# A change to a kernel

A Trainium2 kernel in Tile for eight cores. Each change is traced through the code before it is run; then its result is given, and at the end why.

## The inputs

From the reference program:

~~~python
kernel_name = 'mk_decoder_preln_d1_seqx_r8_fc4bb7'
~~~

The reference program's inputs, by name, type and shape, before any split over the cores:

~~~text
x: bfloat16 [32, 128, 128]
ctx_1024: bfloat16 [32, 77, 128]
L0_attn_Wq: bfloat16 [128, 128]
L0_attn_bq: bfloat16 [128]
L0_attn_Wk: bfloat16 [128, 128]
L0_attn_bk: bfloat16 [128]
L0_attn_Wv: bfloat16 [128, 128]
L0_attn_bv: bfloat16 [128]
L0_attn_Wo: bfloat16 [128, 128]
L0_attn_bo: bfloat16 [128]
L0_attn_m: bfloat16 [16]
L0_xattn_fm_w: bfloat16 [8, 8]
L0_xattn_fm_b: bfloat16 [8]
L0_xattn_fc_w: bfloat16 [128, 256]
L0_xattn_fc_b: bfloat16 [128]
L0_ffn_router_w: bfloat16 [16, 128]
L0_ffn_gate_up_proj: bfloat16 [16, 128, 256]
L0_ffn_down_proj: bfloat16 [16, 128, 128]
L0_ffn_shared_gate_w: bfloat16 [512, 128]
L0_ffn_shared_up_w: bfloat16 [512, 128]
L0_ffn_shared_down_w: bfloat16 [128, 512]
~~~

## The kernel

This version passes the check below. Lines that stand in the diff are not repeated here, as marked.

~~~python
from concourse import mybir
import concourse.bass as bass
AF = mybir.ActivationFunctionType
ALU = mybir.AluOpType
DT = mybir.dt
AX = mybir.AxisListType
F32, F16, BF16 = DT.float32, DT.float16, DT.bfloat16
B, T, D, H, K = 4, 128, 128, 16, 77
# ... lines 9 to 14 stand in the diff
def fv(ap, dims, off=0):
    return bass.AP(ap.tensor, ap.offset + off, [ap.ap[0]] + [list(d) for d in dims])
def kernel(tc, ins, outs):
    nc = tc.nc
    ins = {k: v[:] for k, v in ins.items()}
    x, ctxi = ins["x"], ins["ctx_1024"]
    V, S, P, G = nc.vector, nc.scalar, nc.tensor, nc.gpsimd
    out = outs[0][:]
    with tc.sbuf_pool(name="cst", bufs=1) as cp, tc.sbuf_pool(name="wk", bufs=1) as wp, \
# ... lines 24 to 33 stand in the diff
        brow = ct([1, 3 * D], BF16, "brow")
        cx = ct([K, B, D], BF16, "cx")
        fmw = ct([8, 8], BF16, "fmw")
        fmb = ct([1, 8], BF16, "fmb")
        mrow = ct([1, H], BF16, "mrow")
        wo = ct([128, D], BF16, "wo")
        bo = ct([1, D], BF16, "bo")
        fcb = ct([1, D], BF16, "fcb")
        fcw = ct([128, 256], BF16, "fcw")
        rwt = ct([16, D], BF16, "rwt")
        sgw = ct([128, 4, D], BF16, "sgw")
        suw = ct([128, 4, D], BF16, "suw")
        sdw = ct([128, 4 * D], BF16, "sdw")
        wgu = ct([128, 16, 256], BF16, "wgu")
        wdn = ct([128, 16, 128], BF16, "wdn")
        dma = nc.sync.dma_start
        xr = x.rearrange("b t f -> t b f")
        dma(out=xt[0][:], in_=xr[:, 0:2, :])
        dma(out=xt[1][:], in_=xr[:, 2:4, :])
        for i, n in enumerate(("q", "k", "v")):
            nc.scalar.dma_start(out=wqkv[:, i * D:(i + 1) * D], in_=ins[f"L0_attn_W{n}"])
        for i, n in enumerate(("q", "k", "v")):
            dma(out=brow[:, i * D:(i + 1) * D], in_=ins[f"L0_attn_b{n}"].unsqueeze(0))
        dma(out=fmw[:], in_=ins["L0_xattn_fm_w"])
        dma(out=fmb[:], in_=ins["L0_xattn_fm_b"].unsqueeze(0))
        dma(out=mrow[:], in_=ins["L0_attn_m"].unsqueeze(0))
        dma(out=wo[:], in_=ins["L0_attn_Wo"])
        dma(out=cx[:], in_=ctxi.rearrange("b t f -> t b f"))
        dma(out=bo[:], in_=ins["L0_attn_bo"].unsqueeze(0))
        dma(out=fcb[:], in_=ins["L0_xattn_fc_b"].unsqueeze(0))
        dma(out=fcw[:], in_=ins["L0_xattn_fc_w"])
        dma(out=rwt[:], in_=ins["L0_ffn_router_w"])
        dma(out=sgw[:], in_=ins["L0_ffn_shared_gate_w"].rearrange("(c p) h -> p c h", p=128))
        dma(out=suw[:], in_=ins["L0_ffn_shared_up_w"].rearrange("(c p) h -> p c h", p=128))
# ... lines 68 to 77 stand in the diff
        idh = ct([128, 128], F16, "idh")
        V.tensor_copy(idh[:], identf[:])
# ... lines 80 to 127 stand in the diff
            nm = ct([1, H], F32, "nm")
            V.tensor_scalar(nm[:], mrow[:], -1.0, None, ALU.mult)
            am = ct([1, H], F32, "am")
            V.tensor_tensor(am[:], nm[:], mrow[:], ALU.min)
            S.activation(em[:], am[:], AF.Exp)
            e1 = ct([1, H], F32, "e1")
            V.tensor_scalar(e1[:], em[:], 1.0, None, ALU.add)
            r1 = ct([1, H], F32, "r1")
            V.reciprocal(r1[:], e1[:])
            pos = ct([1, H], F32, "pos")
            V.tensor_scalar(pos[:], mrow[:], 0.0, None, ALU.is_ge)
            om = ct([1, H], F32, "om")
            V.tensor_tensor(om[:], pos[:], em[:], ALU.max)
            sg = ct([1, H], F32, "sgm")
            V.tensor_tensor(sg[:], om[:], r1[:], ALU.mult)
            sm3 = ct([1, H], F32, "sm3")
            S.activation(sm3[:], sg[:], AF.Exp, scale=-lnn)
            scp = pm()
            P.matmul(scp[:, :H], ones32[0:1, :], sm3[:], start=True, stop=True)
            hs8 = ct([128, H], F32, "hs8")
            V.tensor_tensor(hs8[:], scp[:, :H], hm8[:], ALU.mult)
            V.tensor_copy(maskS[:], fv(hs8[:], [(1, 16), (0, 8)]))
        def prep_fm():
            fwp = pm((128, 1024), BF16)
            P.transpose(fwp[:8, :8], fmw[:], idb[:8, :8])
            fwT = ct([8, 16], BF16, "fwT")
            V.tensor_copy(fwT[:, 0:8], fwp[:8, :8])
            V.tensor_scalar(fwT[:, 8:16], fwp[:8, :8], -1.0, None, ALU.mult)
            rep = ct([8, 128], BF16, "rep")
            G.tensor_copy(fv(rep[:], [(8, 16), (1, 8)]), fv(idb[:8, :8], [(0, 16), (1, 8)]))
            brf = ct([1, 16], F32, "brf")
            G.tensor_copy(brf[:, 0:8], fmb[:])
            G.tensor_scalar(brf[:, 8:16], fmb[:], -1.0, None, ALU.mult)
            G.tensor_copy(browf[:], fv(brf[:], [(0, 16), (1, 16)]))
            wfp = pm()
            P.matmul(wfp[:, :16], rep[:], fwT[:], start=True, stop=True)
            wfs = ct([128, 16], F32, "wfs")
            V.tensor_copy(wfs[:], wfp[:, :16])
            V.tensor_tensor(wf[:], fv(wfs[:], [(0, 16), (1, 16)]), fv(hm8[:], [(1, 16), (0, 16)]), ALU.mult)
            bcp = pm()
            P.matmul(bcp[:, :1], browf[:, 0:8, :].rearrange("p h e -> p (h e)"), onesr[:, 0:1], start=True, stop=True)
            V.tensor_scalar(bcol[:], bcp[:, :1], -SH, None, ALU.add)
        def prep_cxT():
            tp = pa((128, 1024), BF16)
            for b in range(B):
                P.transpose(tp[:, b * 78:b * 78 + 77], cx[:, b, :], idb[:K, :K])
            V.tensor_copy(cxT[:], fv(tp[:], [(78, 4), (1, 77)]))
        def prep_k(g):
# ... lines 176 to 185 stand in the diff
                     skip_group_check=True)
            for j in range(2):
                b = b2 * 2 + j
                P.matmul(vp[:K, j * 256:(j + 1) * 256], cxT[:, b, :], wf2, start=False, stop=(j == 1),
                         skip_group_check=True)
            S.activation(vf[b2][:, :, :, 0:16], vp[:K, :].rearrange("p (b h e) -> p b h e", b=2, h=16),
                         AF.Exp, bias=mSH[:K, :])
        def prep_fcT():
            tp = pa((128, 1024), BF16)
            for c in range(2):
                P.transpose(tp[:, c * 128:(c + 1) * 128], fcw[:, c * 128:(c + 1) * 128], idb[:])
            P.transpose(tp[:, 256:272], rwt[:], idb[:16, :16])
            V.tensor_copy(fcT[:].rearrange("p c f -> p (c f)"), tp[:, 0:256])
            V.tensor_copy(rw[:], tp[:, 256:272])
        def prep_sw(k):
            src, dst, sc = ((sgw[:].rearrange("p c h -> p (c h)"), sgT, 1.0),
                            (suw[:].rearrange("p c h -> p (c h)"), suT, 1.0), (sdw[:], sdT, 1.0))[k]
            tp = pa((128, 1024), BF16)
            for c in range(4):
                P.transpose(tp[:, c * 128:(c + 1) * 128], src[:, c * 128:(c + 1) * 128], idb[:])
            S.activation(dst[:].rearrange("p c f -> p (c f)"), tp[:, 0:512], AF.Copy, scale=sc)
        R = [ps.tile([128, 2, D], F32, name=f"R{h}", bufs=1)[:] for h in range(2)]
        def ln_stats(src, name):
            st = wt([128, 2, 6], F32, name + "st")
            mv = wt([128, 2, 2], F32, name + "mv")
            for j in range(2):
                V.bn_stats(st[:, j, :], src[:, j, :])
            for j in range(2):
                V.bn_aggr(mv[:, j, :], st[:, j, :])
            return mv
        def rs_pool(mv, name):
            ve = wt([128, 2], F32, name + "lv")
            V.tensor_scalar(ve[:], mv[:, :, 1], 1e-5, None, ALU.add)
            rs = wt([128, 2], F32, name + "rs")
            G.tensor_tensor(rs[:], ve[:], nh[:, :2], ALU.pow)
            return rs
        def ln_norm(src, mv, rs, name):
            xn = wt([128, 2, D], F16, name + "xn")
# ... lines 224 to 263 stand in the diff
            for st in range(2):
                t1 = wt([128, 64], F32, f"nt1{st}")
                V.scalar_tensor_tensor(t1[:], n2c[:], -0.5, rn, ALU.mult, ALU.mult)
                t2 = wt([128, 64], F32, f"nt2{st}")
                V.tensor_tensor(t2[:], t1[:], rn, ALU.mult)
                r2 = wt([128, 64], F32, f"nr{st}")
# ... lines 270 to 367 stand in the diff
        def xfc(b):
            oh = ohs[b]
            ot = pa((128, 1024), F16)
            for g in range(2):
                P.transpose(ot[:, g * 128:(g + 1) * 128], oh[:, g * 8:(g + 1) * 8, :].rearrange("p h e -> p (h e)"),
                            idh[:])
            oT = wt([128, 256], F16, "oT")
            S.activation(oT[:], ot[:, :256], AF.Copy)
# ... lines 376 to 388 stand in the diff
                         skip_group_check=True)
            lgv = lg[:, :32].rearrange("p (b e) -> p b e", e=16)
            mx = wt([128, 2], F32, "mx")
            V.tensor_reduce(mx[:], lgv, AX.X, ALU.max)
            th = wt([128, 2], F32, "th")
            S.activation(th[:], mx[:], AF.Tanh, scale=0.5)
            oh1 = wt([128, 2, 16], F32, "oh1")
            V.tensor_tensor(oh1[:], lgv, fv(mx[:], [(1, 2), (0, 16)]), ALU.is_equal)
            ei = wt([128, 2, 16], F32, "ei")
            V.tensor_tensor(ei[:], oh1[:], fv(io[:], [(0, 2), (1, 16)]), ALU.mult)
            es = wt([128, 2], F16, "es")
            V.tensor_reduce(es[:], ei[:], AX.X, ALU.max)
            scr = wt([128, 2], F32, "scr")
            V.tensor_scalar(scr[:], th[:], 0.5, 0.5, ALU.mult, ALU.add)
# ... lines 403 to 474 stand in the diff
            with tc.collective(replica_groups=[list(range(8))], shared_outs=[every[:]], sems=1) as cc:
                (recv,) = cc.sems
                cc.remote_dma_broadcast_einops(every[:].rearrange("p r b f -> p r (b f)"),
                                               y[:].rearrange("p b f -> p (b f)"), remote_sem=recv,
                                               repeat="R p f -> S p R f")
                cc.wait_inc(recv, 16, acquire=[every[:]])
# ... lines 481 to 519 stand in the diff
~~~

## The check

Each version is built for the chip and then run in the instruction-level simulator with its race detector on. The run must end, and the outputs must be finite and agree with the reference within bounds. A version can fail by a data race, a semaphore race, a deadlock, NaN or inf, wrong values, a read of memory that it has not written, or a refusal by the build. The simulator fills memory that was never written with NaN and refuses most reads of bytes that still belong to an earlier tile. Tile gives a tile its slot at its first write; tiles of one tag take their slots in the order in which the code first writes them, while other ready work may be reordered; a deadlock over slots is found when the kernel is built.

## Change 1, to the kernel above

~~~diff
--- before.py
+++ after.py
@@ -9,6 +9,7 @@
 SHIFT_LN2 = 6
 SH = SHIFT_LN2 * 0.6931471805599453
 SSCALE = 2.0 ** (2 * SHIFT_LN2) / 128.0 ** 0.5
+OFFSET = 70.0
 def input_shard_spec():
     ax = ("core_a", "core_b", "hbm")
     return {"x": (ax, None, None), "ctx_1024": (ax, None, None)}
@@ -24,10 +25,18 @@
             tc.psum_pool(name="ps", bufs=1) as ps:
         def ct(shape, dt, name):
             return cp.tile(shape, dt, name=name)
+        sfx = [""]
+        kept = {}
+        def kt_(shape, dt, name):
+            if name not in kept:
+                kept[name] = ct(shape, dt, name)
+            return kept[name]
         def wt(shape, dt, name, bufs=2):
-            return wp.tile(shape, dt, name=name, bufs=bufs)
+            return wp.tile(shape, dt, name=name + sfx[0], bufs=1 if sfx[0] else bufs)
         def pa(shape=(128, 512), dt=F32):
-            return ps.tile(list(shape), dt, name="pa", bufs=6, tag="pa")
+            return ps.tile(list(shape), dt, name="pa", bufs=2, tag="pa")
+        def pp():
+            return ps.tile([128, 2, 512], F32, name="pp", bufs=2, tag="pp")
         pm = pa
         xt = [ct([128, 2, D], BF16, f"xt{h}") for h in range(2)]
         wqkv = ct([128, 3 * D], BF16, "wqkv")
@@ -68,10 +77,16 @@
         dma(out=sdw[:], in_=ins["L0_ffn_shared_down_w"])
         dma(out=wgu[:], in_=ins["L0_ffn_gate_up_proj"].rearrange("e h f -> h e f"))
         dma(out=wdn[:], in_=ins["L0_ffn_down_proj"].rearrange("e f h -> f e h"))
+        ones32 = ct([128, 128], F32, "ones32")
+        V.memset(ones32[:], 1.0)
         onesr = ct([1, 128], BF16, "onesr")
         V.memset(onesr[:], 1.0)
-        ones32 = ct([128, 128], F32, "ones32")
-        V.memset(ones32[:], 1.0)
+        nh = ct([128, 4], F32, "nh")
+        V.memset(nh[:], -0.5)
+        offc = ct([128, 1], F32, "offc")
+        V.memset(offc[:], OFFSET)
+        warm = ct([128, 1], F32, "warm")
+        S.activation(warm[:], nh[:, 0:1], AF.Exp)
         identf = ct([128, 128], F32, "identf")
         G.affine_select(out=identf[:], in_=ones32[:], compare_op=ALU.is_equal, fill=0.0, base=0,
                         pattern=[[-1, 128]], channel_multiplier=1)
@@ -80,48 +95,38 @@
         idb = ct([128, 128], BF16, "idb")
         V.tensor_copy(idb[:], identf[:])
         hm8 = ct([128, H], F32, "hm8")
-        G.affine_select(out=hm8[:], in_=ones32[:, :H], compare_op=ALU.is_ge, fill=0.0, base=0,
-                        pattern=[[-8, H]], channel_multiplier=1)
-        G.affine_select(out=hm8[:], in_=hm8[:], compare_op=ALU.is_ge, fill=0.0, base=7,
-                        pattern=[[8, H]], channel_multiplier=-1)
         par = ct([128, 2], F32, "par")
         par8 = ct([128, 2, 4], F32, "par8")
-        for pr in range(2):
-            G.affine_select(out=par8[:, pr, :], in_=ones32[:, :4], compare_op=ALU.is_ge, fill=0.0,
-                            base=-16 * pr, pattern=[[-32, 4]], channel_multiplier=1)
-            G.affine_select(out=par8[:, pr, :], in_=par8[:, pr, :], compare_op=ALU.is_ge, fill=0.0,
-                            base=16 * pr + 15, pattern=[[32, 4]], channel_multiplier=-1)
-        sel4 = ct([128, 4, 4], F32, "sel4")
-        G.affine_select(out=sel4[:], in_=fv(ones32[:], [(4, 4), (1, 4)]), compare_op=ALU.is_equal, fill=0.0, base=0,
-                        pattern=[[-1, 4], [-32, 4]], channel_multiplier=1)
-        nh = ct([128, 4], F32, "nh")
-        V.memset(nh[:], -0.5)
         io = ct([128, 16], F32, "io")
-        G.iota(io[:], pattern=[[-1, 16]], base=16, channel_multiplier=0, allow_small_or_imprecise_dtypes=True)
-        negm = [ct([128, 4, 32], F16, f"negm{j}") for j in range(4)]
-        for j in range(4):
-            G.memset(negm[j][:].rearrange("p i s -> p (i s)"), 0.0)
         mSH = ct([128, 1], F32, "mSH")
-        G.memset(mSH[:], -SH)
         vf = [ct([K, 2, H, 17], F16, f"vf{h}") for h in range(2)]
-        for h in range(2):
-            G.memset(vf[h][:].rearrange("p b h e -> p (b h e)"), 2.0 ** -SHIFT_LN2)
         wf = ct([128, H, 16], BF16, "wf")
         wf2 = wf[:].rearrange("p h e -> p (h e)")
         bcol = ct([128, 1], F32, "bcol")
         browf = ct([1, 16, 16], BF16, "browf")
         maskS = ct([128, H, 8], F32, "maskS")
+        kf = [ct([128, B, K], F16, f"kf{g}") for g in range(2)]
         kblk = [ct([128, B, 2, K], F16, f"kb{g}") for g in range(2)]
-        sel = ct([128, 4, K], F16, "sel")
-        sels = ct([128, 4], F32, "sels")
         cxT = ct([128, B, K], BF16, "cxT")
         fcT = ct([128, 2, D], BF16, "fcT")
         rw = ct([128, 16], BF16, "rw")
         sgT, suT, sdT = [ct([128, 4, D], BF16, n) for n in ("sgT", "suT", "sdT")]
+        def prep_pool():
+            G.affine_select(out=hm8[:], in_=ones32[:, :H], compare_op=ALU.is_ge, fill=0.0, base=0,
+                            pattern=[[-8, H]], channel_multiplier=1)
+            G.affine_select(out=hm8[:], in_=hm8[:], compare_op=ALU.is_ge, fill=0.0, base=7,
+                            pattern=[[8, H]], channel_multiplier=-1)
+            for pr in range(2):
+                G.affine_select(out=par8[:, pr, :], in_=ones32[:, :4], compare_op=ALU.is_ge, fill=0.0,
+                                base=-16 * pr, pattern=[[-32, 4]], channel_multiplier=1)
+                G.affine_select(out=par8[:, pr, :], in_=par8[:, pr, :], compare_op=ALU.is_ge, fill=0.0,
+                                base=16 * pr + 15, pattern=[[32, 4]], channel_multiplier=-1)
+            G.memset(mSH[:], -SH)
+            for h in range(2):
+                G.memset(vf[h][:].rearrange("p b h e -> p (b h e)"), 2.0 ** -SHIFT_LN2)
+            G.iota(io[:], pattern=[[-1, 16]], base=16, channel_multiplier=0, allow_small_or_imprecise_dtypes=True)
         def prep_par():
             V.tensor_reduce(par[:], par8[:], AX.X, ALU.add)
-            V.tensor_reduce(sels[:], sel4[:], AX.X, ALU.add)
-            V.tensor_copy(sel[:], fv(sels[:], [(1, 4), (0, K)]))
         def prep_scale():
             lnn = 4.852030263919617
             em = ct([1, H], F32, "em")
@@ -176,10 +181,14 @@
             kp = pa()
             P.matmul(kp[:, :B * K], wf2[:, g * 128:(g + 1) * 128], cxT[:].rearrange("p b k -> p (b k)"),
                      start=True, stop=True)
-            kf = ct([128, B, K], F16, f"kf{g}")
-            S.activation(kf[:].rearrange("p b k -> p (b k)"), kp[:, :B * K], AF.Exp, bias=bcol[:])
+            S.activation(kf[g][:].rearrange("p b k -> p (b k)"), kp[:, :B * K], AF.Exp, bias=bcol[:])
+        def prep_kd(g):
+            km = ct([128, B], F16, f"km{g}")
+            V.tensor_reduce(km[:], kf[g][:], AX.X, ALU.max)
+            kd = ct([128, B, K], F16, f"kd{g}")
+            V.tensor_tensor(kd[:], kf[g][:], fv(km[:], [(1, B), (0, K)]), ALU.subtract)
             for pr in range(2):
-                V.tensor_scalar(kblk[g][:, :, pr, :], kf[:], par[:, pr:pr + 1], None, ALU.mult)
+                V.tensor_scalar(kblk[g][:, :, pr, :], kd[:], par[:, pr:pr + 1], None, ALU.mult)
         def prep_v(b2):
             vp = pa()
             P.matmul(vp[:K, :], onesr[:, :K], fv(browf[:], [(0, 2), (1, 256)]), start=True, stop=False,
@@ -224,40 +233,42 @@
             for j in range(2):
                 V.tensor_scalar(xn[:, j, :], src[:, j, :], mv[:, j, 0:1], rs[:, j:j + 1], ALU.subtract, ALU.mult)
             return xn
-        def tposed(src, name, eng=None):
+        def tposed(src, name, eng=None, o=None):
             tp = pa((128, 1024), F16)
             for j in range(2):
                 P.transpose(tp[:, j * 128:(j + 1) * 128], src[:, j, :], idh[:])
-            o = wt([128, 256], F16, name)
+            if o is None:
+                o = wt([128, 256], F16, name)
             (eng or S.copy)(o[:], tp[:, :256])
             return o
         def act_copy(o, i, scale=1.0):
             S.activation(o, i, AF.Copy, scale=scale)
-        qks = [None, None]
+        qks, qTs, mms = {}, {}, {}
         def qk_bias(h):
-            qks[h] = [pa() for _ in range(2)]
-            for j in range(2):
-                P.matmul(qks[h][j][:, 0:384], onesr[:], brow[:], start=True, stop=False, skip_group_check=True)
-        def attn(h):
+            qks[h] = pp()
+            for j in range(2):
+                P.matmul(qks[h][:, j, 0:384], onesr[:], brow[:], start=True, stop=False, skip_group_check=True)
+        def at_norm(h):
             mv = ln_stats(xt[h], "l1")
-            rs = rs_pool(mv, "l1")
-            yield
-            xn = ln_norm(xt[h], mv, rs, "l1")
-            xnT = tposed(xn, "xnT", act_copy)
-            yield
+            return mv, rs_pool(mv, "l1")
+        def at_T(h, st):
+            xn = ln_norm(xt[h], st[0], st[1], "l1")
+            return tposed(xn, "xnT", act_copy)
+        n2s, vvs, qkhs = {}, {}, {}
+        def at_qkv(h, xnT):
             qk = qks[h]
+            for j in range(2):
+                P.matmul(qk[:, j, 0:384], xnT[:, j * 128:(j + 1) * 128], wqkv[:], start=False, stop=True,
+                         skip_group_check=True)
             sq = wt([128, 2, 256], F32, "sq")
-            vv = wt([128, 2, D], F16, "vv")
+            S.activation(sq[:], qk[:, :, 0:256], AF.Square)
+            n2s[h] = sq
+        def at_nrm(h):
+            sq = n2s[h]
             n2 = wt([128, 64], F32, "n2")
-            for j in range(2):
-                P.matmul(qk[j][:, 0:384], xnT[:, j * 128:(j + 1) * 128], wqkv[:], start=False, stop=True,
-                         skip_group_check=True)
-                S.activation(sq[:, j, :], qk[j][:, 0:256], AF.Square)
-                V.tensor_reduce(n2[:, 32 * j:32 * j + 32], sq[:, j, :].rearrange("p (h d) -> p h d", d=8), AX.X,
-                                ALU.add)
+            V.tensor_reduce(n2[:], sq[:].rearrange("p b (h d) -> p (b h) d", d=8), AX.X, ALU.add)
             n2c = wt([128, 64], F32, "n2c")
             V.tensor_scalar(n2c[:], n2[:], 1e-24, None, ALU.max)
-            yield
             yi = wt([128, 64], DT.int32, "yi")
             V.tensor_scalar(yi[:], n2c[:].bitcast(DT.int32), -0.5, 1597463007.0, ALU.mult, ALU.add)
             rn = yi[:].bitcast(F32)
@@ -270,98 +281,102 @@
                 V.scalar_tensor_tensor(r2[:], t2[:], 1.5, rn, ALU.add, ALU.mult)
                 rn = r2[:]
             qkh = wt([128, 2, 32, 8], F16, "qkh")
-            for j in range(2):
-                V.tensor_tensor(qkh[:, j, :, :], fv(qk[j][:], [(8, 32), (1, 8)]),
-                                fv(rn, [(1, 32), (0, 8)], off=32 * j), ALU.mult)
-                S.activation(vv[:, j, :], qk[j][:, 256:384], AF.Copy)
-            yield
-            qkf = qkh[:].rearrange("p b h d -> p b (h d)")
+            V.tensor_tensor(qkh[:], fv(qks[h][:], [(512, 2), (8, 32), (1, 8)]), fv(rn, [(32, 2), (1, 32), (0, 8)]),
+                            ALU.mult)
+            qkhs[h] = qkh
+        def at_vv(h):
+            vv = wt([128, 2, D], F16, "vv")
+            S.activation(vv[:], qks[h][:, :, 256:384], AF.Copy)
+            vvs[h] = vv
+        def at_S(h):
+            qkf = qkhs[h][:].rearrange("p b h d -> p b (h d)")
             stp = pa()
             for j in range(2):
-                P.matmul(stp[:, j * 128:(j + 1) * 128], vv[:, j, :], qkf[:, j, 128:256], start=True, stop=True)
-            qT = tposed(qkf[:, :, 0:128], "qT", act_copy)
+                P.matmul(stp[:, j * 128:(j + 1) * 128], vvs[h][:, j, :], qkf[:, j, 128:256], start=True, stop=True)
             stm = wt([128, 2, D], F16, "stm")
             V.tensor_tensor(stm[:], stp[:, :256].rearrange("p (b f) -> p b f", b=2), fv(maskS[:], [(0, 2), (1, 128)]),
                             ALU.mult)
-            yield
+            tp = pa((128, 1024), F16)
+            for j in range(2):
+                P.transpose(tp[:, j * 128:(j + 1) * 128], qkf[:, j, 0:128], idh[:])
+            qTs[h] = ct([128, 256], F16, f"qT{h}")
+            S.activation(qTs[h][:], tp[:, :256], AF.Copy)
+            return stm
+        def at_M(h, stm):
             mp = pa()
             for j in range(2):
                 P.matmul(mp[:, j * 128:(j + 1) * 128], stm[:, j, :], wo[:], start=True, stop=True)
-            mm = wt([128, 2, D], F16, "mm")
-            S.activation(mm[:].rearrange("p b f -> p (b f)"), mp[:, :256], AF.Copy)
-            for j in range(2):
-                P.matmul(R[h][:, j, :], qT[:, j * 128:(j + 1) * 128], mm[:, j, :], start=False, stop=True,
+            mms[h] = ct([128, 2, D], F16, f"mm{h}")
+            S.activation(mms[h][:].rearrange("p b f -> p (b f)"), mp[:, :256], AF.Copy)
+        def x_bo(dst, h):
+            P.matmul(dst, idb[:], xt[h][:], start=True, stop=False, skip_group_check=True)
+            P.matmul(dst, onesr[:], fv(bo[:], [(0, 2), (1, D)]), start=False, stop=False, skip_group_check=True)
+        def attn_add(dst, h):
+            for j in range(2):
+                P.matmul(dst[:, j, :], qTs[h][:, j * 128:(j + 1) * 128], mms[h][:, j, :], start=False, stop=True,
                          skip_group_check=True)
-            yield
-        def r_init():
-            for h in range(2):
-                P.matmul(R[h], idb[:], xt[h][:], start=True, stop=False, skip_group_check=True)
-                P.matmul(R[h], onesr[:], fv(bo[:], [(0, 2), (1, D)]), start=False, stop=False, skip_group_check=True)
-        qf = [None, None]
-        def ln2a(h):
-            mv = ln_stats(R[h], "l2")
-            rs = rs_pool(mv, "l2")
-            x1n = ln_norm(R[h], mv, rs, "l2")
+        def x_fcb(h):
             P.matmul(R[h], onesr[:], fv(fcb[:], [(0, 2), (1, D)]), start=False, stop=False, skip_group_check=True)
+        qf = {}
+        x1 = {}
+        def x1_init(h):
+            x1[h] = pp()[:, 0, 0:256].rearrange("p (b f) -> p b f", b=2)
+            x_bo(x1[h], h)
+        def x1_add(h):
+            attn_add(x1[h], h)
+        def ln2_a(h):
+            mv = ln_stats(x1[h], "l2")
+            return mv, rs_pool(mv, "l2")
+        def ln2_b(h, st):
+            x1n = ln_norm(x1[h], st[0], st[1], "l2")
             x1T = tposed(x1n, "x1T", act_copy)
             qp = pa()
             for g in range(2):
-                P.matmul(qp[:, g * 256:(g + 1) * 256], wf2[:, g * 128:(g + 1) * 128], x1T[:], start=True, stop=True)
+                P.matmul(qp[:, g * 256:(g + 1) * 256], wf2[:, g * 128:(g + 1) * 128], x1T[:], start=True, stop=True,
+                         skip_group_check=True)
             qf[h] = wt([128, 2, 256], F16, "qf")
             S.activation(qf[h][:].rearrange("p g t -> p (g t)"), qp[:], AF.Exp, bias=bcol[:])
-        mTs = {}
-        def xmax(b):
+        pts, ovs, ohs, dcs = {}, {}, {}, {}
+        def scores(b, pi, kk, shift=None):
             q = qf[b // 2]
             t0 = (b % 2) * 128
-            for pi in range(2):
-                at = [pa() for _ in range(2)]
-                for g in range(2):
-                    for ii in range(2):
-                        i = 2 * pi + ii
-                        P.matmul(at[ii][:, g * 154:(g + 1) * 154], q[32 * i:32 * i + 32, g, t0:t0 + 128],
-                                 kblk[g][32 * i:32 * i + 32, b, :, :].rearrange("p r k -> p (r k)"),
-                                 start=True, stop=True, skip_group_check=True)
-                for ii in range(2):
-                    i = 2 * pi + ii
-                    V.tensor_reduce(negm[b][:, i, 0:4], at[ii][:, :308].rearrange("p (s k) -> p s k", k=K),
-                                    AX.X, ALU.max, negate=True)
-        def xmT(b):
-            tp = pa((128, 1024), F16)
-            P.transpose(tp[:, :128], negm[b][:].rearrange("p i s -> p (i s)"), idh[:])
-            mT = wt([128, 128], F16, "mT")
-            V.tensor_copy(mT[:], tp[:, :128])
-            mTs[b] = mT
-        pts = {}
-        def xscore(b, pi):
-            q = qf[b // 2]
-            t0 = (b % 2) * 128
-            pts[b, pi] = wt([K, 8, 128], BF16, "pt", 4)
-            sc = [pa(), pa()]
+            sc = pp()
             for s in range(4):
                 g, pr = divmod(s, 2)
                 for ii in range(2):
                     i = 2 * pi + ii
-                    P.matmul(sc[ii][:K, s * 128:(s + 1) * 128], kblk[g][32 * i:32 * i + 32, b, pr, :],
-                             q[32 * i:32 * i + 32, g, t0:t0 + 128], start=(s == 0), stop=False, skip_group_check=True)
-            for s in range(4):
-                for ii in range(2):
-                    i = 2 * pi + ii
-                    P.matmul(sc[ii][:K, s * 128:(s + 1) * 128], sel[32 * i:32 * i + 32, s, :],
-                             mTs[b][32 * i:32 * i + 32, :], start=False, stop=True, skip_group_check=True)
-            for ii in range(2):
-                i = 2 * pi + ii
-                S.activation(pts[b, pi][:, 4 * ii:4 * ii + 4, :].rearrange("p s t -> p (s t)"), sc[ii][:K, :], AF.Exp,
-                             scale=SSCALE)
-        ohs = {}
-        def xpv(b):
-            ov = pa()
-            for i in range(4):
+                    P.matmul(sc[:K, ii, s * 128:(s + 1) * 128], kk[g][32 * i:32 * i + 32, b, pr, :],
+                             q[32 * i:32 * i + 32, g, t0:t0 + 128], start=(s == 0), stop=(shift is None),
+                             skip_group_check=True)
+            if shift is not None:
+                for s in range(4):
+                    for ii in range(2):
+                        P.matmul(sc[:K, ii, s * 128:(s + 1) * 128], fv(shift[:], [(0, K)], off=4 * (2 * pi + ii) + s),
+                                 idh[:], start=False, stop=True, skip_group_check=True)
+            pts[b, pi] = wt([K, 8, 128], BF16, "pt", 4)
+            if shift is None:
+                S.activation(pts[b, pi][:].rearrange("p s t -> p (s t)"), sc[:K, :, :].rearrange("p i c -> p (i c)"),
+                             AF.Exp, scale=SSCALE, bias=offc[:K, :])
+            else:
+                S.activation(pts[b, pi][:].rearrange("p s t -> p (s t)"), sc[:K, :, :].rearrange("p i c -> p (i c)"),
+                             AF.Exp, scale=SSCALE)
+        def xpv(b, pi):
+            if pi == 0:
+                ovs[b] = pa()
+            ov = ovs[b]
+            for i in (2 * pi, 2 * pi + 1):
                 for s in range(4):
                     h = 8 * (s // 2) + 2 * i + s % 2
-                    P.matmul(ov[:, h * 17:(h + 1) * 17], pts[b, i // 2][:, 4 * (i % 2) + s, :], vf[b // 2][:, b % 2, h, :],
+                    P.matmul(ov[:, h * 17:(h + 1) * 17], pts[b, pi][:, 4 * (i % 2) + s, :], vf[b // 2][:, b % 2, h, :],
                              start=True, stop=True, skip_group_check=True)
+        def xnorm(b):
+            ov = ovs[b]
+            if b % 2 == 0:
+                dcs[b // 2] = wt([128, 2, 16], F32, "dc")
+            dc = dcs[b // 2][:, b % 2, :]
+            V.tensor_scalar(dc, fv(ov[:], [(17, 16)], off=16), 1e-36, None, ALU.max)
             rc = wt([128, 16], F32, "rc")
-            V.reciprocal(rc[:], fv(ov[:], [(17, 16)], off=16))
+            V.reciprocal(rc[:], dc)
             oh = wt([128, 16, 16], F16, "oh")
             V.tensor_tensor(oh[:], fv(ov[:], [(17, 16), (1, 16)]), fv(rc[:], [(1, 16), (0, 16)]), ALU.mult)
             ohs[b] = oh
@@ -376,13 +391,61 @@
             for g in range(2):
                 P.matmul(R[b // 2][:, b % 2, :], oT[:, g * 128:(g + 1) * 128], fcT[:, g, :], start=False, stop=True,
                          skip_group_check=True)
-        PE_POOL = (3, 7, 11, 15)
-        def ffn(h, late):
+        def check():
+            dm = wt([128, 2], F32, "dm")
+            for h in range(2):
+                V.tensor_reduce(dm[:, h:h + 1], dcs[h][:].rearrange("p b e -> p (b e)"), AX.X, ALU.min)
+            vi = wt([128, 2], F32, "vi")
+            V.tensor_scalar(vi[:], dm[:], 1e-34, None, ALU.is_lt)
+            cp_ = pa()
+            for h in range(2):
+                P.matmul(cp_[:1, 0:1], vi[:, h:h + 1], ones32[:, 0:1], start=(h == 0), stop=(h == 1))
+            fl = wt([1, 1], DT.int32, "fl")
+            V.tensor_copy(fl[:], cp_[:1, 0:1])
+            return fl
+        def redo(fl):
+            ET = mybir.EngineType
+            cnt = nc.values_load(fl[0:1, 0:1], engines=(ET.PE, ET.Activation, ET.DVE, ET.Pool), min_val=0, max_val=256)
+            with tc.If(cnt > 0):
+                sfx[0] = "_r"
+                kt = [wt([128, B, 2, K], F16, f"kt{g}") for g in range(2)]
+                for g in range(2):
+                    for pr in range(2):
+                        V.tensor_scalar(kt[g][:, :, pr, :], kf[g][:], par[:, pr:pr + 1], None, ALU.mult)
+                for h in range(2):
+                    x_bo(R[h], h)
+                    attn_add(R[h], h)
+                    x_fcb(h)
+                for b in range(B):
+                    q = qf[b // 2]
+                    t0 = (b % 2) * 128
+                    negm = wt([128, 16], F16, "negm")
+                    for i in range(4):
+                        at = pa()
+                        for g in range(2):
+                            P.matmul(at[:, g * 154:(g + 1) * 154], q[32 * i:32 * i + 32, g, t0:t0 + 128],
+                                     kt[g][32 * i:32 * i + 32, b, :, :].rearrange("p r k -> p (r k)"),
+                                     start=True, stop=True, skip_group_check=True)
+                        V.tensor_reduce(negm[:, 4 * i:4 * i + 4], at[:, :308].rearrange("p (s k) -> p s k", k=K),
+                                        AX.X, ALU.max, negate=True)
+                    for pi in range(2):
+                        scores(b, pi, kt, negm)
+                        xpv(b, pi)
+                    xnorm(b)
+                    xfc(b)
+                f_ln(0)
+                f_T(0)
+                f_route(0)
+                sfx[0] = ""
+        F = [{}, {}]
+        def f_ln(h):
             mv = ln_stats(R[h], "l3")
-            rs = rs_pool(mv, "l3")
-            hn = ln_norm(R[h], mv, rs, "l3")
-            hT = tposed(hn, "hT", act_copy)
-            yield
+            F[h]["st"] = (mv, rs_pool(mv, "l3"))
+        def f_T(h):
+            F[h]["hn"] = ln_norm(R[h], *F[h]["st"], "l3")
+            F[h]["hT"] = tposed(F[h]["hn"], "hT", act_copy, kt_([128, 256], F16, f"hT{h}"))
+        def f_route(h):
+            hT, hn = F[h]["hT"], F[h]["hn"]
             lg = pa()
             for j in range(2):
                 P.matmul(lg[:, j * 16:(j + 1) * 16], hT[:, j * 128:(j + 1) * 128], rw[:], start=True, stop=True,
@@ -403,72 +466,69 @@
             hs = wt([128, 2, D], F16, "hs")
             for j in range(2):
                 V.tensor_scalar(hs[:, j, :], hn[:, j, :], scr[:, j:j + 1], None, ALU.mult)
-            yield
             ep = pa()
             for j in range(2):
                 P.matmul(ep[:, j * 128:(j + 1) * 128], fv(es[:], [(0, 128)], off=j), idh[:], start=True, stop=True,
                          skip_group_check=True)
-            eb = wt([128, 256], F16, "eb")
+            eb = kt_([128, 256], F16, f"eb{h}")
             S.activation(eb[:], ep[:, :256], AF.Copy)
-            hsT = tposed(hs, "hsT", act_copy)
-            yield
-            def glu(g, u, n, name):
-                hh = wt([128, n], BF16, name)
-                if late:
-                    sl = wt([128, n], BF16, name + "s")
-                    S.activation(sl[:], g, AF.Silu)
-                    V.tensor_tensor(hh[:], sl[:], u, ALU.mult)
-                else:
-                    t = wt([128, n], BF16, name + "t")
-                    S.activation(t[:], g, AF.Tanh, scale=0.5)
-                    a = wt([128, n], BF16, name + "a")
-                    V.scalar_tensor_tensor(a[:], t[:], 1.0, g, ALU.add, ALU.mult)
-                    V.scalar_tensor_tensor(hh[:], a[:], 0.5, u, ALU.mult, ALU.mult)
-                return hh
-            mk = [(wt([128, 3, 256], F16, f"mk{q}"), wt([128, 256], F16, f"mp{q}")) for q in range(4)]
-            gu = pa()
-            def masked(q, src, dt, name):
-                m3, m1 = mk[q]
-                x3, x1 = wt([128, 3, 256], dt, name + "3"), wt([128, 256], dt, name + "1")
-                G.tensor_tensor(x1[:], m1[:], src[:], ALU.mult)
-                V.tensor_tensor(x3[:], m3[:], fv(src[:], [(0, 3), (1, 256)]), ALU.mult)
-                return [x3[:, k, :] for k in range(3)] + [x1[:]]
-            def masks(q):
-                V.tensor_scalar(mk[q][1][:], eb[:], float(13 - 4 * q), None, ALU.is_equal)
-                for k in range(3):
-                    V.tensor_scalar(mk[q][0][:, k, :], eb[:], float(16 - 4 * q - k), None, ALU.is_equal)
-            def routed(q):
-                xe = masked(q, hsT, F16, "xe")
-                for k in range(4):
-                    e = 4 * q + k
-                    for j in range(2):
-                        P.matmul(gu[:, j * 256:(j + 1) * 256], wgu[:, e, j * 128:(j + 1) * 128], xe[k],
-                                 start=(e == 0 and j == 0), stop=(e == 15), skip_group_check=True)
-            def shared(c):
-                sg = pa()
+            F[h]["eb"] = eb
+            F[h]["hsT"] = tposed(hs, "hsT", act_copy, kt_([128, 256], F16, f"hsT{h}"))
+            if "mk" not in F[h]:
+                F[h]["mk"] = [(wt([128, 3, 256], F16, f"mk{q}"), wt([128, 256], F16, f"mp{q}")) for q in range(4)]
+        def f_mask(h, q):
+            m3, m1 = F[h]["mk"][q]
+            eb = F[h]["eb"]
+            V.tensor_scalar(m1[:], eb[:], float(13 - 4 * q), None, ALU.is_equal)
+            for k in range(3):
+                V.tensor_scalar(m3[:, k, :], eb[:], float(16 - 4 * q - k), None, ALU.is_equal)
+        def masked(h, q, src, dt, name):
+            m3, m1 = F[h]["mk"][q]
+            x3, x1_ = wt([128, 3, 256], dt, name + "3"), wt([128, 256], dt, name + "1")
+            G.tensor_tensor(x1_[:], m1[:], src[:], ALU.mult)
+            V.tensor_tensor(x3[:], m3[:], fv(src[:], [(0, 3), (1, 256)]), ALU.mult)
+            return [x3[:, k, :] for k in range(3)] + [x1_[:]]
+        def f_gu(h):
+            F[h]["gu"] = pp()[:, 0, :]
+        def f_xe(h, q):
+            xe = masked(h, q, F[h]["hsT"], F16, "xe")
+            gu = F[h]["gu"]
+            for k in range(4):
+                e = 4 * q + k
+                for j in range(2):
+                    P.matmul(gu[:, j * 256:(j + 1) * 256], wgu[:, e, j * 128:(j + 1) * 128], xe[k],
+                             start=(e == 0 and j == 0), stop=(e == 15), skip_group_check=True)
+        def glu(g, u, shape, name):
+            sl, uc, hh = [wt(shape, BF16, name + t) for t in "suh"]
+            S.activation(sl[:], g, AF.Silu)
+            S.activation(uc[:], u, AF.Copy)
+            V.tensor_tensor(hh[:], sl[:], uc[:], ALU.mult)
+            return hh
+        def f_sh(h, cc):
+            hT = F[h]["hT"]
+            sg = pp()
+            for c in range(2):
                 for j, w in ((0, sgT), (1, suT)):
-                    P.matmul(sg[:, j * 256:(j + 1) * 256], w[:, c, :], hT[:], start=True, stop=True,
+                    P.matmul(sg[:, c, j * 256:(j + 1) * 256], w[:, 2 * cc + c, :], hT[:], start=True, stop=True,
                              skip_group_check=True)
-                hh = glu(sg[:, 0:256], sg[:, 256:512], 256, "shh")
+            F[h]["sh", cc] = glu(sg[:, :, 0:256], sg[:, :, 256:512], [128, 2, 256], "sh")
+        def f_shd(h, cc):
+            hh = F[h]["sh", cc]
+            for c in range(2):
                 for j in range(2):
-                    P.matmul(R[h][:, j, :], hh[:, j * 128:(j + 1) * 128], sdT[:, c, :], start=False, stop=False,
-                             skip_group_check=True)
-            for q in range(4):
-                masks(q)
-                routed(q)
-                yield
-                shared(q)
-                yield
-            rh = glu(gu[:, 0:256], gu[:, 256:512], 256, "rhh")
-            yield
-            for q in range(4):
-                he = masked(q, rh, BF16, "he")
-                for k in range(4):
-                    e = 4 * q + k
-                    for j in range(2):
-                        P.matmul(R[h][:, j, :], he[k][:, j * 128:(j + 1) * 128], wdn[:, e, :], start=False,
-                                 stop=(e == 15), skip_group_check=True)
-                yield
+                    P.matmul(R[h][:, j, :], hh[:, c, j * 128:(j + 1) * 128], sdT[:, 2 * cc + c, :], start=False,
+                             stop=False, skip_group_check=True)
+        def f_glu(h):
+            gu = F[h]["gu"]
+            F[h]["rh"] = glu(gu[:, 0:256], gu[:, 256:512], [128, 256], "rh")
+        def f_he(h, q):
+            he = masked(h, q, F[h]["rh"], BF16, "he")
+            for k in range(4):
+                e = 4 * q + k
+                for j in range(2):
+                    P.matmul(R[h][:, j, :], he[k][:, j * 128:(j + 1) * 128], wdn[:, e, :], start=False,
+                             stop=(e == 15), skip_group_check=True)
+        def f_out(h):
             y = wt([128, 2, D], BF16, "y")
             S.activation(y[:], R[h], AF.Copy)
             every = ct([128, 8, 2, D], BF16, f"every{h}")
@@ -481,39 +541,115 @@
             ov_ = out.rearrange("(r b) t f -> t r b f", r=8)
             for j in range(2):
                 nc.sync.dma_start(out=ov_[:, :, 2 * h + j, :], in_=every[:, :, j, :])
-            yield
-        def n(g, k=1):
-            for _ in range(k):
-                next(g, None)
-        qk_bias(0)
-        qk_bias(1)
-        a0, a1 = attn(0), attn(1)
-        for k in range(3):
-            n(a0)
-            n(a1)
-        prep_scale()
-        r_init()
-        n(a0, 9)
-        n(a1, 9)
-        prep_fm()
-        prep_par()
-        prep_cxT()
-        ln2a(0)
-        prep_k(0)
-        prep_k(1)
-        ln2a(1)
-        for b in range(4):
-            xmax(b)
-            xmT(b)
-            xscore(b, 0)
-            xscore(b, 1)
-            if b == 0:
-                prep_v(0)
-                prep_v(1)
-                prep_fcT()
-            xpv(b)
-            xfc(b)
-        for k in range(3):
-            prep_sw(k)
-        n(ffn(0, False), 50)
-        n(ffn(1, True), 50)
+        ET = mybir.EngineType
+        with tc.manual_schedule(engines={ET.PE, ET.Activation, ET.DVE}):
+            qk_bias(0)
+            qk_bias(1)
+            s0 = at_norm(0)
+            s1 = at_norm(1)
+            prep_pool()
+            T0 = at_T(0, s0)
+            at_qkv(0, T0)
+            T1 = at_T(1, s1)
+            at_qkv(1, T1)
+            at_vv(0)
+            at_vv(1)
+            prep_fm()
+            prep_scale()
+            at_nrm(0)
+            prep_cxT()
+            at_nrm(1)
+            st0 = at_S(0)
+            prep_par()
+            at_M(0, st0)
+            st1 = at_S(1)
+            x1_init(0)
+            x1_add(0)
+            m0 = ln2_a(0)
+            at_M(1, st1)
+            x1_init(1)
+            x1_add(1)
+            prep_k(0)
+            prep_k(1)
+            prep_kd(0)
+            ln2_b(0, m0)
+            m1 = ln2_a(1)
+            prep_kd(1)
+            for h in range(2):
+                x_bo(R[h], h)
+                attn_add(R[h], h)
+                x_fcb(h)
+            scores(0, 0, kblk)
+            scores(0, 1, kblk)
+            ln2_b(1, m1)
+            prep_v(0)
+            scores(1, 0, kblk)
+            xpv(0, 0)
+            prep_fcT()
+            scores(1, 1, kblk)
+            xpv(0, 1)
+            xnorm(0)
+            prep_v(1)
+            scores(2, 0, kblk)
+            xpv(1, 0)
+            xfc(0)
+            scores(2, 1, kblk)
+            xpv(1, 1)
+            xnorm(1)
+            scores(3, 0, kblk)
+            xfc(1)
+            xpv(2, 0)
+            scores(3, 1, kblk)
+            xpv(2, 1)
+            xnorm(2)
+            f_ln(0)
+            xfc(2)
+            xpv(3, 0)
+            xpv(3, 1)
+            xnorm(3)
+            fl = check()
+            f_T(0)
+            xfc(3)
+            f_route(0)
+            for k in range(3):
+                prep_sw(k)
+            redo(fl)
+            f_ln(1)
+            f_gu(0)
+            f_mask(0, 0)
+            f_xe(0, 0)
+            f_sh(0, 0)
+            f_T(1)
+            f_mask(0, 1)
+            f_xe(0, 1)
+            f_route(1)
+            f_mask(0, 2)
+            f_shd(0, 0)
+            f_xe(0, 2)
+            f_sh(0, 1)
+            f_mask(0, 3)
+            f_xe(0, 3)
+            f_shd(0, 1)
+            f_glu(0)
+            f_gu(1)
+            f_mask(1, 0)
+            f_xe(1, 0)
+            f_he(0, 0)
+            f_he(0, 1)
+            f_sh(1, 0)
+            f_mask(1, 1)
+            f_xe(1, 1)
+            f_shd(1, 0)
+            f_he(0, 2)
+            f_he(0, 3)
+            f_out(0)
+            f_mask(1, 2)
+            f_xe(1, 2)
+            f_sh(1, 1)
+            f_mask(1, 3)
+            f_xe(1, 3)
+            f_shd(1, 1)
+            f_glu(1)
+            for q in range(4):
+                f_he(1, q)
+            f_out(1)
~~~

### Trace

1. Hunks in order.
 - A constant `OFFSET` appears.
 - Helpers `kt_` and `sfx` appear. Tag `pa` falls from 6 to 2 buffers, and a new tag `pp` holds `[128, 2, 512]` F32 with 2 buffers.
 - Constants move. `offc` and `warm` are new, `sel`, `sels`, `sel4` and the old `negm` go, and the Pool setup moves into `prep_pool`.
 - `kf` is hoisted. `prep_kd` subtracts a per-feature maximum over the keys.
 - `attn` becomes `at_*` functions with `qks` in `pp`; `x1` becomes a separate PSUM copy of the residual.
 - Scores use a fixed bias in place of a row maximum. `check` and `redo` form a guarded fallback under `tc.If`.
 - The FFN is split into `f_*` functions. The order is written out under `tc.manual_schedule` for PE, Activation and DVE.

2. PSUM space. `pa` takes 2 banks. A `pp` tile is 2*512*4 = 4096 bytes, so 2 banks, and two of them take 4. `R0` and `R1` are 1 KiB each, padded to a bank, so 2. The sum is 2+4+2 = 8 banks, exactly the 8 the Trainium skill's PSUM page gives. It fits.

3. `pp` slots: can a first write wait on a later reader?
 - Order of first writes: qks0, qks1, x1_0, x1_1, sc(0,0), sc(0,1), and so on.
 - x1_0 needs qks0 free. Its readers are the Square in `at_qkv(0)`, `at_vv(0)` and `at_nrm(0)`, all earlier. x1_1 likewise follows `at_nrm(1)`.
 - sc(0,0) takes x1_0's place after `ln2_b(0, m0)` has normalised it.
 - sc(0,1) is written before `ln2_b(1, m1)`, while x1_1 still has a reader to come. sc(0,0) is already released by its Exp within `scores(0, 0, kblk)`, so two tiles are live. Even if sc(0,1) were tied to x1_1's slot, the reader is a DVE `ln_norm`, behind `ln2_a(1)` and `prep_kd(1)`, none of which needs sc(0,1).
 - Late: gu0 is first written in `f_xe(0, 0)`, beside one `sg`. gu1 is first written in `f_xe(1, 0)`, after `f_glu(0)`. At most two are live.

4. `pa` slots with only 2.
 - `at_S`: `stp` and `tp`, two. `ln2_b`: `tp` is copied out, then `qp`.
 - `xpv(0, 0)` holds ov0 across `prep_fcT` (one tile) until `xnorm(0)`. ov1 is held while `xfc(0)` takes `ot`: two. `xfc(1)` follows `xnorm(1)`, and ov3 is gone at `xnorm(3)` before `cp_`, `f_T` and `xfc(3)`.
 - In `f_route`, `lg`'s last reader `oh1` precedes `ep`; `ep` and the transpose tile make two.
 - In `redo`, one `at` at a time, then ov alone, then `ot` after `xnorm`.
 No first write needs a slot whose release lies later in the written order.

5. `wt` rings. `pt` has 4: after scores(0,0), (0,1), (1,0) and (1,1), the fifth write, scores(2,0), follows `xpv(0, 0)`. `oh` has 2: oh2 is written after `xfc(0)`. `qf` and `dc` have one per half and two slots. In `redo`, `_r` names with one slot: `pt_r` is written, read by `xpv`, then rewritten; `negm_r` for b=1 follows the scores of b=0. These close.

6. First writers of moved names.
 - `hm8`, `par8`, `io`, `mSH` and the `vf` fill come in `prep_pool`, before `prep_fm`, `prep_scale`, `prep_par`, `prep_v` and `f_route`. `vf[..., 16]` keeps 2^-6 since `prep_v` writes only 0:16.
 - `nh` and `ones32` are set ahead of their readers.
 - `kf[g]` is written in `prep_k(g)` before `prep_kd(g)`.
 - `dcs[h]` gets both halves (b=0,1 and 2,3) before `check`.
 - `kt_` tiles `hT0`, `eb0`, `hsT0` are written unconditionally first, then possibly rewritten in `redo`. `hn` from `l3xn_r` is read only inside the branch, and `mk` is made outside it. Nothing after the branch reads a branch-only tile.

7. Accumulation bits.
 - `qk_bias` writes bank j with start, then `at_qkv` adds with start=False: 384 columns, one bank each.
 - `x_bo` starts x1 or `R[h]` over 256 columns; the bias, `attn_add`, `fcb` and `xfc` all add onto set bits.
 - In `scores`, ii picks the bank. s=0 starts and clears it; s=1..3 find clear bits and overwrite. The two 32-row strips of one pass write different banks, so the PSUM page's row-tile collision is not met.
 - `redo`'s `at` has one strip per bank tile. Its shift matmul uses all 128 rows and follows in the same queue, so it needs the strip the scores used.
 - `gu` starts only at e=0, j=0, and j=1 finds clear bits.

8. Residual order. `f_ln(0)` stands after `xfc(0)` and `xfc(1)`, which complete `R[0]`. `f_ln(1)` stands after `xfc(3)` and `redo`, so it sees the rebuilt `R[1]`. `f_T(1)` reads `R[1]` before `f_shd(1, 0)`. x1 lacks `fcb`, as the second LayerNorm's input needs.

9. Shapes. `fv(qks[h][:], [(512, 2), (8, 32), (1, 8)])` against `rn` `[(32, 2), (1, 32), (0, 8)]`: both [128,2,32,8], and n2 index 32*b+h agrees. The operands are one PSUM and one SBUF. Score Exp: [77,1024] in and [77, 8*128] out, with index 4*ii+s as `xpv` reads. Shift: lhsT [128,77] with step 0 and rhs `idh` give out[k,t] = negm[t], offset 4*i+s, as the reduce wrote. `glu` copies u to SBUF first. No Pool instruction touches PSUM.

10. Numbers: can the missing row maximum give inf or 0/0? q>0 and kd = k - max <= 0, so the exponent is at most 70: e^70 = 2.5e30, and 77 of them stay far below fp32's limit. Subtracting q·km is constant over the keys, so softmax is unchanged. Small sums are floored at 1e-36, whose reciprocal 1e36 is finite. A sum under 1e-34 sets `vi`, and `redo` recomputes with true maxima. F16 rounding of kd costs a relative 2^-11 of a distance bounded near 150 for a row's best key; keys much farther away than that one carry small weights.

11. `check` counts at most 128 per half, 256 in all, matching `max_val=256`. The engines named are the four used in the branch: PE, Activation, DVE, and Pool for `pow`. No DMA stands inside. Cores may branch differently, but collectives lie outside, so a peer is only delayed. Whether the builder accepts `tc.If` inside `manual_schedule` is not shown.

12. Forecast. No fault follows from the printed lines. The riskiest new access is sc(0,1)'s first write while x1_1 is live; it is closed by the Exp of `scores(0, 0, kblk)`, which frees a slot, and by a DVE reader independent of it. The residual doubt lies in the conditional block. A pass is expected.

Verdict before the run: it passes the check (chance of passing: 76 in 100).

### Result

The version passed the check.

## Why change 1 passed

A near version deadlocked:

~~~text
concourse.bass_interp.DeadlockException: Deadlock detected!
Tile pt_703 (needed by I-657, BassTileConditionalBlock from kernel.py::400) is waiting for a slot of tag 'pt' (without tag= or offset=, a tile's tag is its name) of pool 'wk' (bufs=4); only 2 of that tag's slots are held (by pt_602, pt_629), but this control-flow block can't start until as many are free as its body uses.
If the tiles on a line above must be live at the same time, raise bufs= for their tag or give some of them another tag.
Core 0, ins I-840, InstBNStats from kernel.py::215 deadlocked waiting for instruction I-753, InstMatmult from kernel.py::385 to complete in instruction I-840
[cut]
~~~

From that version to this one (the hunks that bear on the fault; 5 others are left out):

~~~diff
--- before.py
+++ after.py
@@ -26,6 +26,12 @@
         def ct(shape, dt, name):
             return cp.tile(shape, dt, name=name)
+        sfx = [""]
+        kept = {}
+        def kt_(shape, dt, name):
+            if name not in kept:
+                kept[name] = ct(shape, dt, name)
+            return kept[name]
         def wt(shape, dt, name, bufs=2):
-            return wp.tile(shape, dt, name=name, bufs=bufs)
+            return wp.tile(shape, dt, name=name + sfx[0], bufs=1 if sfx[0] else bufs)
         def pa(shape=(128, 512), dt=F32):
             return ps.tile(list(shape), dt, name="pa", bufs=2, tag="pa")
@@ -385,29 +392,33 @@
                 P.matmul(R[b // 2][:, b % 2, :], oT[:, g * 128:(g + 1) * 128], fcT[:, g, :], start=False, stop=True,
                          skip_group_check=True)
-        def check(h):
-            dm = wt([128, 1], F32, "dm")
-            V.tensor_reduce(dm[:], dcs[h][:].rearrange("p b e -> p (b e)"), AX.X, ALU.min)
-            vi = wt([128, 1], F32, "vi")
+        def check():
+            dm = wt([128, 2], F32, "dm")
+            for h in range(2):
+                V.tensor_reduce(dm[:, h:h + 1], dcs[h][:].rearrange("p b e -> p (b e)"), AX.X, ALU.min)
+            vi = wt([128, 2], F32, "vi")
             V.tensor_scalar(vi[:], dm[:], 1e-34, None, ALU.is_lt)
             cp_ = pa()
-            P.matmul(cp_[:1, 0:1], vi[:], ones32[:, 0:1], start=True, stop=True)
+            for h in range(2):
+                P.matmul(cp_[:1, 0:1], vi[:, h:h + 1], ones32[:, 0:1], start=(h == 0), stop=(h == 1))
             fl = wt([1, 1], DT.int32, "fl")
             V.tensor_copy(fl[:], cp_[:1, 0:1])
             return fl
-        def redo(h, fl):
-            cnt = nc.values_load(fl[0:1, 0:1], engines=(mybir.EngineType.PE, mybir.EngineType.Activation,
-                                                        mybir.EngineType.DVE), min_val=0, max_val=128)
+        def redo(fl):
+            ET = mybir.EngineType
+            cnt = nc.values_load(fl[0:1, 0:1], engines=(ET.PE, ET.Activation, ET.DVE, ET.Pool), min_val=0, max_val=256)
             with tc.If(cnt > 0):
-                x_bo(R[h], h)
-                attn_add(R[h], h)
-                x_fcb(h)
-                kt = [wt([128, B, 2, K], F16, f"kt{g}", 1) for g in range(2)]
+                sfx[0] = "_r"
+                kt = [wt([128, B, 2, K], F16, f"kt{g}") for g in range(2)]
                 for g in range(2):
                     for pr in range(2):
                         V.tensor_scalar(kt[g][:, :, pr, :], kf[g][:], par[:, pr:pr + 1], None, ALU.mult)
-                for b in (2 * h, 2 * h + 1):
-                    q = qf[h]
+                for h in range(2):
+                    x_bo(R[h], h)
+                    attn_add(R[h], h)
+                    x_fcb(h)
+                for b in range(B):
+                    q = qf[b // 2]
                     t0 = (b % 2) * 128
-                    negm = wt([128, 16], F16, "negm", 1)
+                    negm = wt([128, 16], F16, "negm")
                     for i in range(4):
                         at = pa()
@@ -423,4 +434,8 @@
                     xnorm(b)
                     xfc(b)
+                f_ln(0)
+                f_T(0)
+                f_route(0)
+                sfx[0] = ""
         F = [{}, {}]
         def f_ln(h):
@@ -588,5 +603,4 @@
             xpv(2, 1)
             xnorm(2)
-            redo(0, fl0)
             f_ln(0)
             xfc(2)
@@ -600,5 +614,5 @@
             for k in range(3):
                 prep_sw(k)
-            redo(1, fl1)
+            redo(fl)
             f_ln(1)
             f_gu(0)
~~~

The weakest place is entry to the `tc.If` in `redo`. The rule comes from the message: a control-flow block "can't start until as many are free as its body uses". Slots it needs that are held by tiles its body does not use must therefore be released by instructions outside and ahead of it.

In the near version `redo(0, fl0)` stood after `xnorm(2)`. Its body covered two b and two pi, so four `pt` tiles on the shared tag with bufs=4. Two slots were held, by pt_602 and pt_629, likely the tiles of `scores(3, 0, kblk)` and `scores(3, 1, kblk)`. Their readers, the `xpv(3, …)` calls, were written after the block, and the hand-ordered engines could not bring them forward.

Here two lines keep it right. `name=name + sfx[0], bufs=1 if sfx[0] else bufs` gives the body its own `pt_r`, whose slot nothing outside holds. `redo(fl)` also stands after `xpv(3, 1)`, so every ordinary `pt` has been read.

The unsuffixed PSUM tags remain shared. At `redo(fl)` every `pa` tile, through `prep_sw`, has its reader ahead of the block, every score `pp` tile has had its Exp, and `gu` is first written afterwards. Running without the suffix but with the later call is not run.

On a chip. No chip run of this version is shown, and a pass in the simulator leaves that open.

The trace in hindsight. The forecast was right. Steps 3 and 4 decided most of it: the recounted orders for `pp` and `pa` hold, with at most two tiles live of each. The real hazard was only partly met: step 5 checked the `_r` rings from inside ("written, read by `xpv`, then rewritten"), and no step asked which slots must be free before the conditional block begins, or why `sfx` exists. Step 11 left open that `tc.If` inside `manual_schedule` might be refused; the pass settles that the build accepts it. Whether the branch was taken in the run is not shown. Step 10's rounding argument is an estimate, which the comparison with the reference settles for these inputs' outputs only.

To carry over. When a conditional block is put into a hand-ordered Tile schedule, count for each tag the slots its body uses and those held at its entry by tiles that the body does not use; where the two together exceed `bufs`, see that those holders' last readers are written before the block, raise `bufs=`, or give the body its own tag.
